# A change to a kernel

A Trainium2 kernel in raw Bass. Each change is traced through the code before it is run; then its result is given, and at the end why.

## The inputs

From the reference program:

~~~python
kernel_name = 'mk_sandwich_d1_jaxref_r8_51b853'
_drawn_inputs = setup_inputs
def setup_inputs(seed: int=0):
    np.random.seed(seed)
    _w = jnp.asarray
    def _L0_attn_setup():
        import jax, jax.numpy as jnp
        import numpy as np
        import math
        D_MODEL = 128
        NUM_HEADS = 16
        D_HEAD = D_MODEL // NUM_HEADS
        BATCH = 4
        SEQ = 256
        def _trunc_normal(key, shape, sd):
            return sd * jax.random.truncated_normal(key, -3.0, 3.0, shape, dtype=jnp.float32)
        key = jax.random.key(seed)
        kx, kq, kk, kv, ko = jax.random.split(key, 5)
        sd = (2.0 / (NUM_HEADS * D_HEAD + D_MODEL)) ** 0.5
        x = jax.random.normal(kx, (BATCH, SEQ, D_MODEL), dtype=jnp.float32)
        WQ = _trunc_normal(kq, (NUM_HEADS, D_HEAD, D_MODEL), sd)
        WK = _trunc_normal(kk, (NUM_HEADS, D_HEAD, D_MODEL), sd)
        WV = _trunc_normal(kv, (NUM_HEADS, D_HEAD, D_MODEL), sd)
        WO = _trunc_normal(ko, (NUM_HEADS, D_MODEL, D_HEAD), sd)
        return {'x': x, 'WQ': WQ, 'WK': WK, 'WV': WV, 'WO': WO}
    _L0_attn_in = _L0_attn_setup()
    def _L0_ffn_setup():
        import jax, jax.numpy as jnp
        import numpy as np
        E, D, F = (8, 128, 512)
        B, S = (4, 256)
        def _layernorm(x, g, b, eps=1e-05):
            mu = jnp.mean(x, axis=-1, keepdims=True)
            var = jnp.var(x, axis=-1, keepdims=True)
            return (x - mu) * jax.lax.rsqrt(var + eps) * g + b
        key = jax.random.key(seed)
        ks = jax.random.split(key, 5)
        return {'input_features': jax.random.normal(ks[0], (B, S, D), jnp.float32), 'centroids': jax.random.normal(ks[1], (E, D), jnp.float32) * 0.1, 'ln_g': jnp.ones((E, D), jnp.float32), 'ln_b': jnp.zeros((E, D), jnp.float32), 'w1': jax.random.normal(ks[2], (E, F, D), jnp.float32) * (1.0 / np.sqrt(D).astype(np.float32)), 'b1': jnp.zeros((E, F), jnp.float32), 'w2': jax.random.normal(ks[3], (E, D, F), jnp.float32) * (1.0 / np.sqrt(F).astype(np.float32)), 'b2': jnp.zeros((E, D), jnp.float32)}
    _L0_ffn_in = _L0_ffn_setup()
    _d = {'L0_attn_x': _L0_attn_in['x'], 'L0_attn_WQ': _L0_attn_in['WQ'], 'L0_attn_WK': _L0_attn_in['WK'], 'L0_attn_WV': _L0_attn_in['WV'], 'L0_attn_WO': _L0_attn_in['WO'], 'L0_ffn_centroids': _L0_ffn_in['centroids'], 'L0_ffn_ln_g': _L0_ffn_in['ln_g'], 'L0_ffn_ln_b': _L0_ffn_in['ln_b'], 'L0_ffn_w1': _L0_ffn_in['w1'], 'L0_ffn_b1': _L0_ffn_in['b1'], 'L0_ffn_w2': _L0_ffn_in['w2'], 'L0_ffn_b2': _L0_ffn_in['b2']}
    _x0 = _d['L0_attn_x']
    _d['L0_attn_x'] = jax.random.normal(jax.random.fold_in(jax.random.key(seed), 1), (16, 256, 128), dtype=_x0.dtype)
    del _x0
    return _d
def setup_inputs(seed=0):
    import zlib
    import numpy as np
    out = dict(_drawn_inputs(seed))
    spreads = {'L0_ffn_ln_g': (1.0, 0.2),
     'L0_ffn_ln_b': (0.0, 0.368),
     'L0_ffn_b1': (0.0, 0.375),
     'L0_ffn_b2': (0.0, 0.271)}
    factors = {}
    for name, (base, spread) in spreads.items():
        noise = np.random.default_rng([zlib.crc32(name.encode()), seed]).standard_normal(out[name].shape)
        drawn = base * np.exp(spread * noise) if base else spread * noise
        out[name] = jnp.asarray(drawn.astype(out[name].dtype))
    for name, factor in factors.items():
        out[name] = (out[name] * factor).astype(out[name].dtype)
    return out
~~~

## The kernel

This version passes the check below. Parts that the changes do not touch are left out, as marked.

~~~python
from contextlib import ExitStack
import numpy as np
import concourse.bass as bass
from concourse import mybir
ALU = mybir.AluOpType
ACT = mybir.ActivationFunctionType
AX_X = mybir.AxisListType.X
F32 = mybir.dt.float32
BF16 = mybir.dt.bfloat16
I32 = mybir.dt.int32
U32 = mybir.dt.uint32
P = 128
EPS = 1e-5
NEG = -1e30
class Nth:
# ... lines 16 to 19 left out
    def times(self, a, b=0):
        return a * self.k + b
    def turns(self, ring, a, b=0):
        return a * (self.k // ring) + b
    def slot(self, ring):
        return self.k % ring
    def follows(self, n):
        return self.k >= n
    def pick(self, table, width=1, step=1, b=0):
        at = self.times(step, b)
        return table[:, at:at + width]
def sandwich_kernel(nc, x, attn_w, w1x, w2t, b2, cent_t, out):
    B, SEQ, D = x.shape
    NH = 16
    DH = D // NH
    E = w1x.shape[0]
    F = w2t.shape[1] // E
    NT = B * SEQ // P
# ... lines 38 to 43 left out
    TOK, GATE, EPSV, BIAS, RSTD, GAIN = range(D, D + 6)
    ROW = D + 6
    CAP = (NT + 1) * P
    BASE = P * P
    assert (E - 1) * (NT + 1) + NT - P <= 2 * P
    assert D == P and SEQ == 2 * P and B % 2 == 0
    RING = 3
    UB, XR, OR, WR, ZR = 3, 14, 4, 4, 4
# ... lines 52 to 54 left out
    xs_dram = nc.dram_tensor("xs_rows", (E * CAP + P, ROW), F32, kind="Internal").ap()
    qk_dram = nc.dram_tensor("qk_parts", (RING, 2, 3, DH, NH, SEQ), BF16, kind="Internal").ap()
    with ExitStack() as ctx:
        def sb(name, shape, dt=F32):
            return ctx.enter_context(nc.sbuf_tensor(name, shape, dt))
# ... lines 60 to 63 left out
        wat = sb("wat", [P, 4, D])
        w1s = sb("w1s", [P, WR, FX])
        w2_tab = sb("w2_tab", [P, E * FC * D])
        b2_tab = sb("b2_tab", [P, E * D])
        cent = sb("cent", [P, E])
        ident = sb("ident", [P, P])
        identb = sb("identb", [P, P], BF16)
        causal = sb("causal", [P, 4, P], BF16)
        before = sb("before", [P, P])
        beforeb = sb("beforeb", [P, P], BF16)
# ... lines 74 to 81 stand in the diff
        vex = sb("vex", [P, NT])
        rsx = sb("rsx", [P, NT])
        nbx = sb("nbx", [P, NT])
        stx = sb("stx", [P, NT, 6])
        xn = sb("xn", [P, RING, 2, D])
# ... lines 87 to 100 left out
        on = sb("on", [P, 2, NH, DH])
        onT = sb("onT", [P, SEQ])
        yb = sb("yb", [P, RING, 2, D])
# ... lines 104 to 107 left out
        rs_y = sb("rs_y", [P, 2])
        ve_x2 = sb("ve_x2", [P, 2, 2])
        st_wo = sb("st_wo", [P, 6])
        mv_wo = sb("mv_wo", [P, 2])
        wo = sb("wo", [P, D])
        centc = sb("centc", [P, E])
        fT = sb("fT", [P, 2, P])
        aff = sb("aff", [P, NT, E])
        amax = sb("amax", [P, NT])
        amaxr = sb("amaxr", [P, NT])
        eneg = sb("eneg", [P, NT])
        down = sb("down", [P, E])
        steps = sb("steps", [P, NT])
        slots = sb("slots", [P, ST])
        starts = sb("starts", [P, E])
        hotk = sb("hotk", [P, NT, E])
        key = sb("key", [P, NT])
        hot = sb("hot", [P, NT, E], BF16)
        run = sb("run", [P, NT + 1, E], BF16)
        run0 = sb("run0", [P, E])
        rank = sb("rank", [P, NT, E])
# ... lines 129 to 135 stand in the diff
        ntile = sb("ntile", [P, 4, E])
        over = sb("over", [P, 2, ST, E])
        skip = sb("skip", [P, E])
        esel = sb("esel", [P, ST])
        rowf = sb("rowf", [P, 2, ST])
        eidx = sb("eidx", [P, ST], I32)
        rows_at = sb("rows_at", [P, ST], I32)
        def carve(table, *shapes):
            flat = table[:].rearrange("p a b c d -> p (a b c d)" if len(table.shape) == 5 else
                                      "p a b c -> p (a b c)" if len(table.shape) == 4 else "p a b -> p (a b)")
            at, views = 0, []
            for shape in shapes:
                n = int(np.prod(shape))
                view = flat[:, at:at + n]
                if len(shape) == 2:
                    view = view.rearrange("p (a b) -> p a b", b=shape[1])
                if len(shape) == 3:
                    view = view.rearrange("p (a b c) -> p a b c", b=shape[1], c=shape[2])
# ... lines 154 to 160 stand in the diff
        vez = sb("vez", [P, ZR])
        rsz = sb("rsz", [P, ZR])
        nbz = sb("nbz", [P, ZR])
        S = ps("S", [P, 2, 512])
# ... lines 165 to 167 left out
        MA = ps("MA", [P, 512])
        MB = ps("MB", [P, 512])
        names = ("w_attn w_cent w_ffn x_in x_next x_rest qzero kone ids_r consts pmem vmem vones "
# ... lines 171 to 184 stand in the diff
        out_s = [sem(f"out_s{p}") for p in range(OR)]
# ... lines 186 to 191 stand in the diff
            return vaug[:, p].rearrange("p t (a o j) n -> p (t a) o j n", o=2, j=4)
        NA = FC // 2
        def hidden(p, c):
# ... lines 195 to 197 left out
        def iterations(eng, step):
            for i in range(B + 4):
# ... lines 200 to 208 left out
        def expert(eng, t):
            return eng.value_load(t.pick(eidx)[0:1], min_val=0, max_val=E - 1)
# ... lines 211 to 213 left out
        def pad(eng, experts):
            for e in experts:
                end = eng.value_load(ends[0:1, e:e + 1], min_val=e * CAP, max_val=(e + 1) * CAP - P)
                eng.dma_start(xs_dram[bass.ds(end, P), :], fill[:, :]).then_inc(s["pads"], 16)
# ... lines 218 to 227 stand in the diff
                if b.follows(RING):
                    sp.wait_ge(aug_in[p], b.turns(RING, 96))
                sp.dma_start(qk_dram[p].rearrange("s c d h t -> (d h) (s c) t"), qkp[:, p]).then_inc(qk_w[p], 16)
            def parts_in(b):
                p = b.slot(RING)
                sp.wait_ge(qk_w[p], b.turns(RING, 16, 16))
                if b.follows(RING):
                    sp.wait_ge(s["st1_r"], b.times(NG, -NG * (RING - 1)))
                row = 0
                for n in (3, 2, 1):
                    rows = n * DH
                    sp.dma_start(qaug[row:row + rows, p], qk_dram[p, 0, 0:n].rearrange("c d h t -> (c d) h t"))\
                        .then_inc(aug_in[p], 16)
                    sp.dma_start(kaug[row:row + rows, p], qk_dram[p, 1, 3 - n:3].rearrange("c d h t -> (c d) h t"))\
                        .then_inc(aug_in[p], 16)
                    row += rows
            def shift(b, half):
                p = b.slot(RING)
                sp.wait_ge(s["sh_d"], b.times(2, half + 1))
                if b.follows(RING):
                    sp.wait_ge(s["st1_r"], b.times(NG, -NG * (RING - 1)))
                sp.dma_start(qaug[SHIFT:P, p, 8 * half:8 * half + 8].rearrange("c h (q t) -> c (h q) t", t=P),
                             nmT[:, p, half]).then_inc(sh_in[half], 16)
            parts_out(Nth(0))
            sp.wait_ge(s["qzero"], 1)
            sp.wait_ge(s["kone"], 1)
            parts_in(Nth(0))
            parts_out(Nth(1))
            sp.wait_ge(s["qzero"], 3)
            sp.wait_ge(s["kone"], 3)
            parts_in(Nth(1))
            shift(Nth(0), 0)
            def step(i):
# ... lines 261 to 268 left out
                if i.k <= UB or B + 1 - E + UB < i.k <= B:
                    e = i.k if i.k <= UB else i.k - (B + 1 - E)
                    sp.dma_start(w2_tab[:, e * FC * D:(e + 1) * FC * D], w2t[:, e * FC * D:(e + 1) * FC * D])\
                        .then_inc(s["w_ffn"], 16)
                if i.k == 0:
                    sp.dma_start(cent[:, :], cent_t).then_inc(s["w_cent"], 16)
                    sp.dma_start(b2_tab[:, :], b2.rearrange("(o e) d -> o (e d)", o=1).to_broadcast([P, E * D]))\
                        .then_inc(s["w_ffn"], 16)
            iterations(sp, step)
            sp.wait_ge(s["ends_d"], 1)
            pad(sp, range(0, E, 2))
            def w1_next(t):
                e = expert(sp, t)
                if t.follows(WR):
                    sp.wait_ge(s["h_r"], t.times(2, 2 - 2 * WR))
                    sp.wait_ge(s["ha_d"], t.times(1, 1 - WR))
                    sp.wait_ge(s["hd_d"], t.times(1, 1 - WR))
                sp.dma_start(w1s[:, t.slot(WR)], w1x[bass.ds(e, 1)].rearrange("o d f -> (o d) f"))\
                    .then_inc(w1_in[t.slot(WR)], 16)
            def rows_in(t):
                q = t.slot(XR)
                row = sp.value_load(t.pick(rows_at)[0:1], min_val=0, max_val=E * CAP)
                if t.follows(XR):
                    gone = t.plus(-XR)
                    sp.wait_ge(out_s[gone.slot(OR)], gone.turns(OR, 16, 16))
                sp.dma_start(xs[:, q], xs_dram[bass.ds(row, P), :]).then_inc(xs_in[q], 16)
            sp.wait_ge(s["rt"], 1)
# ... lines 296 to 303 stand in the diff
            w1_next(Nth(3))
            for t in range(ST):
                if t >= WR:
# ... lines 307 to 309 left out
            for p in range(OR):
                sp.wait_ge(out_s[p], 16 * len(range(p, ST, OR)))
        @block.gpsimd
        def _(pool):
            g = nc.gpsimd
            two_ones = float(np.array([0x3F803F80], np.uint32).view(np.float32)[0])
            g.memset(ident[:, :], 0.0).then_inc(s["pmem"], 1)
            g.memset(mhalf[:, :], -0.5).then_inc(s["consts"], 1)
            pool.wait_ge(s["pmem"], 1)
            g.affine_select(out=ident[:, :], in_=ident[:, :], compare_op=ALU.not_equal, fill=1.0, base=0,
                            pattern=[[-1, P]], channel_multiplier=1).then_inc(s["consts"], 1)
# ... lines 321 to 328 left out
            def low(b):
                p = b.slot(RING)
                pool.wait_ge(s["mid_d"], b.times(1, 1))
                if b.follows(RING):
                    pool.wait_ge(qk_w[p], b.turns(RING, 16))
                g.tensor_tensor(part(p, 2), res1[:, :, :], part(p, 1), op=ALU.subtract).then_inc(s["parts_d"], 1)
            def select(i, gr):
                v = p0[:, gr % 2, :, 0:P]
                pool.wait_ge(s["exp0"], i.times(NG, gr + 1))
                g.affine_select(out=v, in_=v, compare_op=ALU.is_ge, fill=0.0, base=0,
                                pattern=[[0, 4], [1, P]], channel_multiplier=-1).then_inc(s["sel0"], 1)
                pool.wait_ge(s["exp1"], i.times(NG, gr + 1))
                v = p1[:, gr % 2]
                g.affine_select(out=v, in_=v, compare_op=ALU.is_ge, fill=0.0, base=0,
                                pattern=[[0, 4], [1, P]], channel_multiplier=-1).then_inc(s["sel1"], 1)
            def power(b, n):
                pool.wait_ge(s["ln_ve"], b.times(2, n + 1))
# ... lines 346 to 366 stand in the diff
            g.memset(ones[:, :], 1.0).then_inc(s["consts"], 1)
            g.tensor_copy(identb[:, :], ident[:, :]).then_inc(s["consts"], 1)
            pool.wait_ge(s["pmem"], 3)
            g.affine_select(out=causal[:, :, :], in_=causal[:, :, :], compare_op=ALU.is_ge, fill=NEG, base=0,
                            pattern=[[0, 4], [-1, P]], channel_multiplier=1).then_inc(s["consts"], 1)
            g.affine_select(out=before[:, :], in_=before[:, :], compare_op=ALU.is_gt, fill=0.0, base=0,
                            pattern=[[1, P]], channel_multiplier=-1).then_inc(s["consts"], 1)
            g.memset(kaug[:, 1].bitcast(F32), two_ones).then_inc(s["kone"], 1)
# ... lines 375 to 381 stand in the diff
                g.iota(table[:, :], [[by, table.shape[-1]]], base=base, channel_multiplier=0,
                       allow_small_or_imprecise_dtypes=True).then_inc(s["consts"], 1)
            pool.wait_ge(s["consts"], 11)
            for table, by in ((run[:, 0], run0), (beforeb, before), (onesb, ones)):
                g.tensor_copy(table[:, :], by[:, :]).then_inc(s["consts"], 1)
            pool.wait_ge(s["ids_r"], 3)
            g.iota(fill[:, TOK:TOK + 1].bitcast(I32), [[0, 1]], base=NT * P, channel_multiplier=1).then_inc(s["ids_r"], 1)
# ... lines 389 to 395 stand in the diff
                if t:
                    select(t, 0)
                    select(t, 1)
                if ln:
                    power(ln, 0)
# ... lines 401 to 405 left out
                    scatter(last, 0)
                if ln:
# ... lines 408 to 415 stand in the diff
                    low(b)
            iterations(pool, step)
            def leave(t):
                p, q = t.slot(OR), t.slot(XR)
                pool.wait_ge(s["zo_d"], t.times(1, 1))
                g.indirect_dma_start(out=out.rearrange("b t d -> (b t) d"),
                                     out_offset=bass.IndirectOffsetOnAxis(ap=xs[:, q, TOK:TOK + 1].bitcast(U32), axis=0),
                                     in_=zo[:, p, :], in_offset=None, bounds_check=NT * P - 1, oob_is_err=False)\
                    .then_inc(out_s[p], 16)
            def power_z(t):
                p = t.slot(ZR)
                pool.wait_ge(s["ve_z"], t.times(1, 1))
                if t.follows(ZR):
# ... lines 429 to 437 left out
        def _(act):
            a = nc.scalar
            def xnT_out(b):
# ... lines 441 to 444 left out
                a.activation(xnT[:, p], MA[:, 0:SEQ], ACT.Copy).then_inc(s["xnT_d"], 1)
            def high(b):
                p = b.slot(RING)
                act.wait_ge(s["qk_r"], b.times(1, 1))
                if b.follows(RING):
                    act.wait_ge(qk_w[p], b.turns(RING, 16))
# ... lines 451 to 455 left out
            def shift_out(b, half):
# ... lines 457 to 460 left out
                a.activation(nmT[:, p, half], (MA, MB)[half][:, 0:P // 2].bitcast(BF16)[0:32, 0:P], ACT.Copy).then_inc(s["sh_d"], 1)
            def v_out(b):
# ... lines 463 to 468 left out
                src = MB[:, 0:SEQ].rearrange("p (g o j d) -> p g o j d", o=2, j=4, d=DH)
# ... lines 470 to 485 left out
            def onT_out(i):
                act.wait_ge(s["onT_r"], i.times(1, 1))
                if i.follows(1):
                    act.wait_ge(s["y_r"], i.times(1))
                a.activation(onT[:, :], MA[:, 0:SEQ], ACT.Copy).then_inc(s["onT_d"], 1)
            def y_out(i):
                act.wait_ge(s["y_r"], i.times(1, 1))
                if i.follows(RING):
                    act.wait_ge(s["x2_d"], i.times(1, 1 - RING))
                a.activation(yb[:, i.slot(RING)], MA[:, 0:SEQ].rearrange("p (t d) -> p t d", t=2), ACT.Copy).then_inc(s["y_d"], 1)
            def fT_out(i):
                act.wait_ge(s["fT_r"], i.times(1, 1))
                if i.follows(1):
                    act.wait_ge(s["ar_r"], i.times(1))
                a.activation(fT[:, :, :], MA[:, 0:SEQ].rearrange("p (t n) -> p t n", t=2), ACT.Copy).then_inc(s["fT_d"], 1)
            def affinities_and_ranks_out(n, ln, last):
                act.wait_ge(s["ar_r"], n.times(1, 1))
                if ln:
                    ins = a.activation(ln.pick(aff, 2, 2), MB[:, 0:2 * E].rearrange("p (t e) -> p t e", e=E), ACT.Copy)
                if last:
                    ins = a.activation(last.pick(rank, 2, 2), MB[:, 2 * E:4 * E].rearrange("p (t e) -> p t e", e=E), ACT.Copy)
                ins.then_inc(s["ar_d"], 1)
            def exp_negative(i):
                act.wait_ge(s["am_d"], i.times(1, 1))
                a.activation(i.pick(eneg, 2, 2), i.pick(amaxr, 2, 2), ACT.Exp, scale=-1.0).then_inc(s["ex_d"], 1)
            def normalise_x(b):
                n = next(n for n, (lo, hi) in enumerate(STATS) if lo <= 2 * b.k < hi)
# ... lines 513 to 519 stand in the diff
            for n in (0, 1):
                xnT_out(Nth(n))
                high(Nth(n))
# ... lines 523 to 529 left out
            def step(i):
                t, new, nxt, old, l2, ln, last = (at(i, n) for n in (0, 3, 1, -1, -2, -3, -4))
# ... lines 532 to 542 left out
                if ln:
                    fT_out(ln)
# ... lines 545 to 574 left out
            def normalise(t):
                q = t.slot(XR)
                act.wait_ge(xs_in[q], t.turns(XR, 16, 16))
                if t.follows(2):
                    act.wait_ge(s["xsT_r"], t.times(1, -1))
                a.activation(nh[:, t.slot(2)], xs[:, q, 0:D], ACT.Identity, scale=xs[:, q, GAIN:GAIN + 1],
                             bias=xs[:, q, BIAS:BIAS + 1]).then_inc(s["nh_d"], 1)
# ... lines 582 to 588 left out
            def enter(t):
                p = t.slot(2)
                act.wait_ge(w1_in[t.slot(WR)], t.turns(WR, 16, 16))
# ... lines 592 to 616 left out
        def _(pe):
# ... lines 618 to 649 left out
            def scores_by_query(b, gr, u):
                p = b.slot(RING)
                n = 3 * gr + u
                if n == 0:
                    pe.wait_ge(aug_in[p], b.turns(RING, 96, 96))
# ... lines 655 to 705 left out
            def transpose_o(i):
                take_m(1)
                pe.wait_ge(s["o_ev"], i.times(1, 1))
                for qb in (0, 1):
                    for half in (0, 1):
                        at = 2 * qb + half
                        last = nc.tensor.transpose(MB[:, at * P:(at + 1) * P], oT[:, half, qb * P:(qb + 1) * P], ident[:, :])
                last.then_inc(s["otr_r"], 1)
                m_free[1] = [("on_d", i.times(1, 1))]
            def transpose_on(i):
                take_m(0)
                pe.wait_ge(s["on_d"], i.times(1, 1))
                for qb in (0, 1):
                    last = nc.tensor.transpose(MA[:, qb * P:(qb + 1) * P], on[:, qb].rearrange("p h v -> p (h v)"), ident[:, :])
                last.then_inc(s["onT_r"], 1)
                m_free[0] = [("onT_d", i.times(1, 1))]
            def project_o(i):
                take_m(0)
                if i.k == 0:
                    pe.wait_ge(s["wo_d"], 1)
                for qb in (0, 1):
                    last = mm(MA[:, qb * P:(qb + 1) * P], onT[:, qb * P:(qb + 1) * P], wo[:, :], start=True, stop=True)
                last.then_inc(s["y_r"], 1)
                m_free[0] = [("y_d", i.times(1, 1))]
            def transpose_f(i):
# ... lines 731 to 737 stand in the diff
                take_m(1)
                pe.wait_ge(s["w_cent"], 16)
                mm(MB[:, 0:E], ones[:, :], cent[:, :], start=True, stop=True).then_inc(s["cm_r"], 1)
                m_free[1] = [("cm_d", 1)]
            def affinities_and_ranks(n, ln, last):
                take_m(1)
                if ln:
                    pe.wait_ge(s["fT_d"], ln.times(1, 1))
                    for t in (0, 1):
                        ins = mm(MB[:, t * E:(t + 1) * E], fT[:, t], centc[:, :], start=True, stop=True)
                if last:
                    pe.wait_ge(s["run_d"], last.times(2, 2))
                    rank_m = MB[:, 2 * E:4 * E].rearrange("p (t e) -> p t e", e=E)
                    mm(rank_m, beforeb[:, :], last.pick(hot, 2, 2), start=True, stop=False)
                    ins = mm(rank_m, onesb[:, :], last.pick(run, 2, 2), start=False, stop=True)
                ins.then_inc(s["ar_r"], 1)
                m_free[1] = [("ar_d", n.times(1, 1))]
# ... lines 755 to 770 left out
            def step(i):
                t, new, nxt, old, l2, ln, last = (at(i, n) for n in (0, 3, 1, -1, -2, -3, -4))
# ... lines 773 to 811 left out
            mm(MA[:, 0:E], onesb[:, :], run[:, NT], start=True, stop=True).then_inc(s["total_r"], 1)
# ... lines 813 to 815 left out
            def enter(t):
# ... lines 817 to 820 left out
                nc.tensor.transpose((MA, ST1[:, 0])[p][:, 0:P], nh[:, p], ident[:, :]).then_inc(s["xsT_r"], 1)
            def up(t):
                p = t.slot(2)
                pe.wait_ge(w1_in[t.slot(WR)], t.turns(WR, 16, 16))
# ... lines 825 to 831 left out
            def down_(t):
# ... lines 833 to 837 left out
                for c in range(FC):
                    if c == NA:
                        pe.wait_ge(s["hd_d"], t.times(1, 1))
                    last = mm((O[:, 0], MB)[p][:, 0:D], hs[:, p, c], w2_tab[:, bass.ds(e * (FC * D) + c * D, D)],
# ... lines 842 to 853 left out
        def _(dve):
# ... lines 855 to 857 left out
                v.memset(vgroups(p)[:, :, 1, :, 16 + DH:17 + DH], 1.0).then_inc(s["vones"], 1)
            def x_stats(n, k=None):
                lo, hi = STATS[n]
# ... lines 861 to 867 stand in the diff
                lo, hi = STATS[n]
                dve.wait_ge(s["st_x"], n + 1)
                for t in range(lo, hi):
                    last = v.bn_aggr(mvx[:, t], stx[:, t])
                last.then_inc(s["agg_x"], 1)
                dve.wait_ge(s["agg_x"], n + 1)
                v.tensor_scalar_add(vex[:, lo:hi], mvx[:, lo:hi, 1], EPS).then_inc(s["ve_x"], 1)
            v.memset(qaug[:, 0].bitcast(F32), 0.0).then_inc(s["qzero"], 1)
            dve.wait_ge(s["x_in"], 16)
            x_stats(0)
            x_variance(0)
            def x_bias(n):
                lo, hi = STATS[n]
                dve.wait_ge(s["rs_x"], n + 1)
                v.scalar_tensor_tensor(out=nbx[:, lo:hi], in0=mvx[:, lo:hi, 0], scalar=-1.0, in1=rsx[:, lo:hi],
                                       op0=ALU.mult, op1=ALU.mult).then_inc(s["nb_x"], 1)
# ... lines 884 to 890 stand in the diff
            def residue(b):
                dve.wait_ge(s["hi_d"], b.times(1, 1))
                if b.follows(1):
# ... lines 894 to 896 left out
            def maxima(b, gr, u):
# ... lines 898 to 904 left out
                v.tensor_reduce(dst, S[:, n % 2].rearrange("p (j n) -> p j n", j=k), op=ALU.max, axis=AX_X,
# ... lines 906 to 910 left out
            def shift_parts(b, half):
                p = b.slot(RING)
                src = nmf[:, p, 8 * half:8 * half + 8].rearrange("p h q -> p (h q)")
# ... lines 914 to 916 left out
                v.tensor_copy(nmp[:, p, half, 0], src).then_inc(s["nm_hi"], 1)
                dve.wait_ge(s["nm_hi"], b.times(2, half + 1))
                v.tensor_tensor(nmp[:, p, half, 1], src, nmp[:, p, half, 0], ALU.subtract).then_inc(s["nm_d"], 1)
            def divide(i):
                mo = MB[:, :].rearrange("p (h n) -> p h n", n=16)
                dve.wait_ge(s["otr_r"], i.times(1, 1))
                v.reciprocal(rden[:, :], mo[:, :, DH]).then_inc(s["rden_d"], 1)
                dve.wait_ge(s["rden_d"], i.times(1, 1))
                if i.follows(1):
                    dve.wait_ge(s["onT_r"], i.times(1))
                v.tensor_tensor(on[:, :, :, :].rearrange("p b h d -> p (b h) d"), mo[:, :, 0:DH],
                                rden[:, :].unsqueeze(2).to_broadcast([P, 2 * NH, DH]), ALU.mult).then_inc(s["on_d"], 1)
            def centre_wo(n):
                if n == 0:
                    v.bn_stats(st_wo[:, :], wat[:, 3]).then_inc(s["wo_st"], 1)
                if n == 1:
                    dve.wait_ge(s["wo_st"], 1)
                    v.bn_aggr(mv_wo[:, :], st_wo[:, :]).then_inc(s["wo_ag"], 1)
                if n == 2:
                    dve.wait_ge(s["wo_ag"], 1)
                    v.tensor_scalar(wo[:, :], wat[:, 3], mv_wo[:, 0:1], None, ALU.subtract).then_inc(s["wo_d"], 1)
            def centre_centroids():
                dve.wait_ge(s["cm_r"], 1)
                v.scalar_tensor_tensor(out=centc[:, :], in0=MB[:, 0:E], scalar=-1.0 / D, in1=cent[:, :],
                                       op0=ALU.mult, op1=ALU.add).then_inc(s["cm_d"], 1)
# ... lines 942 to 948 stand in the diff
                dve.wait_ge(s[("y_d", "x2_d")[n]], b.times(1, 1))
                for t in (0, 1):
                    last = v.bn_stats(st_ln[:, n, t], ln_src(b, n)(t))
                last.then_inc(s["ln_st"], 1)
            def ln_aggregate(b, n):
                dve.wait_ge(s["ln_st"], b.times(2, n + 1))
                if n and b.follows(2):
                    dve.wait_ge(s["ln_sh"], b.times(1, -1))
                for t in (0, 1):
                    last = v.bn_aggr(moments(b, n)[:, t], st_ln[:, n, t])
                last.then_inc(s["ln_ag"], 1)
            def ln_variance(b, n):
                dve.wait_ge(s["ln_ag"], b.times(2, n + 1))
                var = moments(b, n)[:, :, 1]
# ... lines 963 to 981 stand in the diff
                    dve.wait_ge(s["ar_d"], b.times(1, 1))
                    v.tensor_reduce(b.pick(amax, 2, 2), b.pick(aff, 2, 2), op=ALU.max, axis=AX_X).then_inc(s["chosen"], 1)
                    return
                dve.wait_ge(s["chosen"], b.times(4, n))
                if n == 1:
                    for t in (0, 1):
                        last = v.scalar_tensor_tensor(
                            out=b.pick(hotk, 1, 2, t).rearrange("p o e -> p (o e)"),
                            in0=b.pick(aff, 1, 2, t).rearrange("p o e -> p (o e)"),
                            scalar=b.pick(amax, 1, 2, t), in1=down[:, :], op0=ALU.is_equal, op1=ALU.mult)
                if n == 2:
                    last = v.tensor_reduce(b.pick(key, 2, 2), b.pick(hotk, 2, 2), op=ALU.max, axis=AX_X)
                if n == 3:
                    last = v.tensor_tensor(b.pick(hot, 2, 2), down[:, :].unsqueeze(1).to_broadcast([P, 2, E]),
                                           b.pick(key, 2, 2).unsqueeze(2).to_broadcast([P, 2, E]), ALU.is_equal)
                last.then_inc(s["chosen"], 1)
            def count(b, t):
                if t == 0:
                    dve.wait_ge(s["chosen"], b.times(4, 4))
                if t or b.follows(1):
                    dve.wait_ge(s["run_d"], b.times(2, t))
                v.tensor_tensor(b.pick(run, 1, 2, t + 1), b.pick(run, 1, 2, t), b.pick(hot, 1, 2, t), ALU.add)\
                    .then_inc(s["run_d"], 1)
# ... lines 1005 to 1025 stand in the diff
                    dve.wait_ge(s["ar_d"], b.times(1, 2))
                    v.tensor_tensor(b.pick(posw, 2, 2), b.pick(rank, 2, 2), b.pick(hot, 2, 2),
                                    ALU.mult).then_inc(s["pw_d"], 1)
                if n == 1:
                    dve.wait_ge(s["pw_d"], b.times(1, 1))
                    v.tensor_reduce(b.pick(posf, 2, 2), b.pick(posw, 2, 2), op=ALU.add, axis=AX_X).then_inc(s["pf_d"], 1)
                if n == 2:
                    dve.wait_ge(s["pf_d"], b.times(1, 1))
                    v.tensor_scalar(pos[:, b.slot(RING)], b.pick(posf, 2, 2), float(BASE), None, ALU.add).then_inc(s["pos_d"], 1)
            dve.wait_ge(s["rs_x"], 1)
            normalise_x(Nth(0))
            dve.wait_ge(s["x_next"], 16)
            x_stats(1)
            x_variance(1)
            v.memset(vaug[:, 0], 0.0).then_inc(s["vmem"], 1)
# ... lines 1041 to 1049 left out
            dve.wait_ge(s["x_rest"], 16)
# ... lines 1051 to 1147 left out
            def link(ins):
                chain[0] += 1
                ins.then_inc(s["tl"], 1)
                dve.wait_ge(s["tl"], chain[0])
            dve.wait_ge(s["total_r"], 1)
            v.tensor_scalar(ends[:, :], MA[:, 0:E], float(BASE), None, ALU.add).then_inc(s["ends_d"], 1)
# ... lines 1154 to 1171 left out
            v.tensor_scalar(rows_at[:, :], rowf[:, 1], float(E * CAP), None, ALU.min).then_inc(s["rt"], 1)
# ... lines 1173 to 1175 left out
            def relu(t):
                p = t.slot(2)
                dve.wait_ge(w1_in[t.slot(WR)], t.turns(WR, 16, 16))
# ... lines 1179 to 1184 left out
            def add_bias(t):
# ... lines 1186 to 1188 left out
                v.tensor_tensor(zb[:, p], (O[:, 0], MB)[p][:, 0:D], b2_tab[:, bass.ds(e * D, D)], ALU.add).then_inc(s["zb_d"], 1)
            def residual(t):
# ... lines 1191 to 1194 left out
                v.scalar_tensor_tensor(out=zf[:, z], in0=zb[:, p], scalar=xs[:, q, GATE:GATE + 1], in1=xs[:, q, 0:D],
                                       op0=ALU.mult, op1=ALU.add).then_inc(s["zf_d"], 1)
            def statistics(t):
                dve.wait_ge(s["zf_d"], t.times(1, 1))
                v.bn_stats(stz[:, t.slot(2)], zf[:, t.slot(ZR)]).then_inc(s["st_z"], 1)
# ... lines 1200 to 1207 left out
            def z_bias(t):
                z = t.slot(ZR)
                dve.wait_ge(s["rs_z"], t.times(1, 1))
                v.scalar_tensor_tensor(out=nbz[:, z:z + 1], in0=mvz[:, z, 0:1], scalar=-1.0, in1=rsz[:, z:z + 1],
                                       op0=ALU.mult, op1=ALU.mult).then_inc(s["nb_z"], 1)
            def add_x(t):
                p, q = t.slot(2), t.slot(XR)
                dve.wait_ge(s["zn_d"], t.times(1, 1))
                if t.follows(OR):
                    dve.wait_ge(out_s[t.slot(OR)], t.turns(OR, 16))
                v.tensor_tensor(zo[:, t.slot(OR)], zn[:, p], xs[:, q, 0:D], ALU.add).then_inc(s["zo_d"], 1)
# ... lines 1219 to 1237 left out
def kernel(L0_attn_x, L0_attn_WQ, L0_attn_WK, L0_attn_WV, L0_attn_WO, L0_ffn_centroids, L0_ffn_ln_g, L0_ffn_ln_b,
# ... lines 1239 to 1254 left out
    ins, args = {}, {}
    for name, value in arrays.items():
        value = np.ascontiguousarray(value)
        ins[f"in_{name}"] = value
        args[name] = nc.dram_tensor(f"in_{name}", value.shape, mybir.dt.from_np(value.dtype), kind="ExternalInput").ap()
# ... lines 1260 to 1262 left out
~~~

## The check

Each version is built for the chip and then run in the instruction-level simulator with its race detector on. The run must end, and the outputs must be finite and agree with the reference within bounds. A version can fail by a data race, a semaphore race, a deadlock, NaN or inf, wrong values, a read of memory that it has not written, or a refusal by the build. The simulator fills memory that was never written with NaN and refuses most reads of bytes that still belong to an earlier tile.

## Change 1, to the kernel above

~~~diff
--- before.py
+++ after.py
@@ -74,8 +74,7 @@
         ones = sb("ones", [P, P])
         onesb = sb("onesb", [P, P], BF16)
         mhalf = sb("mhalf", [P, NT])
-        x_all = sb("x_all", [P, NT, D])
-        pay = sb("pay", [P, RING, 2, ROW])
+        x_all = sb("x_all", [P, NT, ROW])
         fill = sb("fill", [P, ROW])
         fill_at = sb("fill_at", [P, 1], I32)
         mvx = sb("mvx", [P, NT, 2])
@@ -129,7 +128,6 @@
         posw = sb("posw", [P, NT, E])
         posf = sb("posf", [P, NT])
         pos = sb("pos", [P, RING, 2], I32)
-        tokid = sb("tokid", [P, NT], I32)
         cnt = sb("cnt", [P, E])
         ends = sb("ends", [P, E], I32)
         above = sb("above", [P, E, NT])
@@ -154,7 +152,7 @@
                 views.append(view)
                 at += n
             return views
-        (xs,) = carve(x_all, (XR, ROW))
+        xs = x_all[:, 0:XR]
         nh, nT, hs, zb, zf, zn, zo = carve(vaug, (2, D), (2, P), (2, FC, P), (2, D), (ZR, D), (2, D), (OR, D))
         stz = sb("stz", [P, 2, 6])
         mvz = sb("mvz", [P, ZR, 2])
@@ -171,14 +169,13 @@
                  "st_x agg_x ve_x rs_x nb_x xn_r xnT_r xnT_d qk_r hi_d r1_d mid_d parts_d "
                  "v_r v_d s_r red nm_hi nm_d shT_r sh_d st0_r st1_r exp0 exp1 sel0 sel1 pv o_ev "
                  "otr_r rden_d on_d onT_r onT_d y_r y_d "
-                 "ln_st ln_ag ln_ve ln_rs x2_d fT_r wo_st wo_ag wo_d cm_r cm_d am_d fT_d ar_r ar_d id_in "
+                 "ln_st ln_ag ln_ve ln_rs x2_d fT_r wo_st wo_ag wo_d cm_r cm_d am_d fT_d ar_r ar_d "
                  "ln_sh chosen ex_d al_p al_d run_d pw_d pf_d pos_d total_r tl ends_d rt pads "
                  "nh_d xsT_r nT_d h_r ha_d hd_d z_r zb_d zf_d st_z agg_z ve_z rs_z nb_z zn_d zo_d").split()
         s = {n: sem(n) for n in names}
         qk_w = [sem(f"qk_w{p}") for p in range(RING)]
         aug_in = [sem(f"aug_in{p}") for p in range(RING)]
         sh_in = [sem(f"sh_in{h}") for h in (0, 1)]
-        FIRST_SCAT = (UB + 1 - 2) % RING
         scat = [sem(f"scat{p}") for p in range(RING)]
         w1_in = [sem(f"w1_in{p}") for p in range(WR)]
         xs_in = [sem(f"xs_in{p}") for p in range(XR)]
@@ -186,6 +183,11 @@
         STATS = [(0, 2), (2, 2 * RING), (2 * RING, 4 * RING), (4 * RING, NT // 2 + 2 * RING), (NT // 2 + 2 * RING, NT)]
         block = ctx.enter_context(nc.Block())
         LAST = B - 1
+        def x_row(b, t):
+            return x_all[:, b.times(2, t), 0:D]
+        def x_field(b, n, width=1):
+            field = x_all[:, b.times(2):b.times(2) + 2, n:n + width]
+            return field if width > 1 else field.rearrange("p t o -> p (t o)")
         def part(p, c):
             return qkp[:, p, c:6 - c:5 - 2 * c, :]
         def vgroups(p):
@@ -218,10 +220,10 @@
         @block.sync
         def _(sp):
             xv = x.rearrange("b (t p) d -> p (b t) d", p=P)
-            sp.dma_start(x_all[:, 0:2, :], xv[:, 0:2, :]).then_inc(s["x_in"], 16)
+            sp.dma_start(x_all[:, 0:2, 0:D], xv[:, 0:2, :]).then_inc(s["x_in"], 16)
             sp.dma_start(wat[:, :, :], attn_w.rearrange("k p n -> p k n")).then_inc(s["w_attn"], 16)
-            sp.dma_start(x_all[:, 2:2 * RING, :], xv[:, 2:2 * RING, :]).then_inc(s["x_next"], 16)
-            sp.dma_start(x_all[:, 2 * RING:NT, :], xv[:, 2 * RING:NT, :]).then_inc(s["x_rest"], 16)
+            sp.dma_start(x_all[:, 2:2 * RING, 0:D], xv[:, 2:2 * RING, :]).then_inc(s["x_next"], 16)
+            sp.dma_start(x_all[:, 2 * RING:NT, 0:D], xv[:, 2 * RING:NT, :]).then_inc(s["x_rest"], 16)
             def parts_out(b):
                 p = b.slot(RING)
                 sp.wait_ge(s["parts_d"], b.times(1, 1))
@@ -296,8 +298,8 @@
             w1_next(Nth(0))
             w1_next(Nth(1))
             for p in range(RING):
-                sp.wait_ge(scat[p], 32 * len(range(p, B, RING)) + 16 * (p == FIRST_SCAT))
-            sp.wait_ge(s["pads"], 16 * E)
+                sp.wait_ge(scat[p], 32 * len(range(p, B, RING)))
+            sp.wait_ge(s["pads"], 16 * (E + 1))
             for t in range(LEAD):
                 rows_in(Nth(t))
             w1_next(Nth(2))
@@ -346,21 +348,17 @@
                 if n == 0:
                     ins = g.tensor_tensor(rs_y[:, :], ve_y[:, :], mhalf[:, 0:2], op=ALU.pow)
                 else:
-                    ins = g.tensor_tensor(pay[:, b.slot(RING), :, RSTD:RSTD + 2], ve_x2[:, :, :],
+                    ins = g.tensor_tensor(x_field(b, RSTD, 2), ve_x2[:, :, :],
                                           mhalf[:, 0:4].rearrange("p (t n) -> p t n", n=2), op=ALU.pow)
                 ins.then_inc(s["ln_rs"], 1)
-            def number(b):
-                pool.wait_ge(s["x2_d"], b.times(1, 1))
-                g.tensor_copy(pay[:, b.slot(RING), :, TOK].bitcast(I32), b.pick(tokid, 2, 2)).then_inc(s["id_in"], 1)
             def scatter(b, t):
                 p = b.slot(RING)
                 if t == 0:
                     pool.wait_ge(s["ln_sh"], b.times(1, 1))
-                    pool.wait_ge(s["id_in"], b.times(1, 1))
                     pool.wait_ge(s["al_d"], b.times(1, 1))
                     pool.wait_ge(s["pos_d"], b.times(1, 1))
                 g.indirect_dma_start(out=xs_dram, out_offset=bass.IndirectOffsetOnAxis(ap=pos[:, p, t:t + 1].bitcast(U32), axis=0),
-                                     in_=pay[:, p, t, :], in_offset=None).then_inc(scat[p], 16)
+                                     in_=x_all[:, b.times(2, t), :], in_offset=None).then_inc(scat[p], 16)
             low(Nth(0))
             g.memset(causal[:, :, :], 0.0).then_inc(s["pmem"], 1)
             g.memset(before[:, :], 1.0).then_inc(s["pmem"], 1)
@@ -375,7 +373,7 @@
             g.memset(kaug[:, 2].bitcast(F32), two_ones).then_inc(s["kone"], 1)
             low(Nth(1))
             power_x(2)
-            g.iota(tokid[:, :], [[P, NT]], base=0, channel_multiplier=1).then_inc(s["ids_r"], 1)
+            g.iota(x_all[:, :, TOK].bitcast(I32), [[P, NT]], base=0, channel_multiplier=1).then_inc(s["ids_r"], 1)
             g.memset(fill[:, :], 0.0).then_inc(s["ids_r"], 1)
             g.iota(fill_at[:, :], [[0, 1]], base=E * CAP, channel_multiplier=1).then_inc(s["ids_r"], 1)
             for table, by, base in ((down, -1, E), (steps, P, 0), (slots, 1, 0), (starts, CAP, -BASE), (run0, CAP // P, -P)):
@@ -389,7 +387,7 @@
             g.memset(fill[:, EPSV:EPSV + 1], 1.0).then_inc(s["ids_r"], 1)
             pool.wait_ge(s["ids_r"], 5)
             g.indirect_dma_start(out=xs_dram, out_offset=bass.IndirectOffsetOnAxis(ap=fill_at[:, 0:1].bitcast(U32), axis=0),
-                                 in_=fill[:, :], in_offset=None).then_inc(scat[FIRST_SCAT], 16)
+                                 in_=fill[:, :], in_offset=None).then_inc(s["pads"], 16)
             low(Nth(2))
             def step(i):
                 t, ln, last = at(i, 0), at(i, -2), at(i, -4)
@@ -408,8 +406,6 @@
                     power(ln, 1)
                 if last:
                     scatter(last, 1)
-                if ln:
-                    number(ln)
                 if i.k < 2:
                     power_x(i.k + 3)
                 if b := at(i, 3):
@@ -513,7 +509,7 @@
                 act.wait_ge(s["nb_x"], n - 1)
                 act.wait_ge(s["xnT_r"], b.times(1, 1 - RING))
                 for t in (0, 1):
-                    src = b.pick(x_all, 1, 2, t).rearrange("p o d -> p (o d)")
+                    src = x_row(b, t)
                     last = a.activation(xn[:, b.slot(RING), t], src, ACT.Identity, scale=b.pick(rsx, 1, 2, t),
                                         bias=b.pick(nbx, 1, 2, t))
                 last.then_inc(s["xn_r"], 1)
@@ -731,7 +727,7 @@
                 take_m(0)
                 pe.wait_ge(s["x2_d"], i.times(1, 1))
                 for t in (0, 1):
-                    last = nc.tensor.transpose(MA[:, t * P:(t + 1) * P], pay[:, i.slot(RING), t, 0:D], ident[:, :])
+                    last = nc.tensor.transpose(MA[:, t * P:(t + 1) * P], x_row(i, t), ident[:, :])
                 last.then_inc(s["fT_r"], 1)
                 m_free[0] = [("fT_d", i.times(1, 1))]
             def centroid_sums():
@@ -861,7 +857,7 @@
                 if k is not None:
                     lo, hi = lo + k, min(lo + k + 1, hi)
                 for t in range(lo, hi):
-                    ins = v.bn_stats(stx[:, t], x_all[:, t])
+                    ins = v.bn_stats(stx[:, t], x_all[:, t, 0:D])
                     if t == STATS[n][1] - 1:
                         ins.then_inc(s["st_x"], 1)
             def x_variance(n):
@@ -884,7 +880,7 @@
             def normalise_x(b):
                 p = b.slot(RING)
                 for t in (0, 1):
-                    src = b.pick(x_all, 1, 2, t).rearrange("p o d -> p (o d)")
+                    src = x_row(b, t)
                     last = v.tensor_scalar(xn[:, p, t], src, b.pick(mvx, 1, 2, t)[:, :, 0], b.pick(rsx, 1, 2, t),
                                            ALU.subtract, ALU.mult)
                 last.then_inc(s["xn_r"], 1)
@@ -942,7 +938,7 @@
             def ln_src(b, n):
                 if n == 0:
                     return lambda t: yb[:, b.slot(RING), t]
-                return lambda t: pay[:, b.slot(RING), t, 0:D]
+                return lambda t: x_row(b, t)
             def moments(b, n):
                 return mv_x2[:, b.slot(2)] if n else mv_y[:, :]
             def ln_stats(b, n):
@@ -963,19 +959,16 @@
                 if n == 0:
                     last = v.tensor_scalar_add(ve_y[:, :], var, EPS)
                 else:
-                    v.tensor_scalar(pay[:, b.slot(RING), :, EPSV], var, EPS, EPS * EPS, ALU.mult, ALU.add)
+                    v.tensor_scalar(x_field(b, EPSV), var, EPS, EPS * EPS, ALU.mult, ALU.add)
                     v.tensor_scalar_add(ve_x2[:, :, 0], var, EPS)
                     last = v.tensor_scalar(ve_x2[:, :, 1], var, 1.0 + EPS, EPS * EPS, ALU.mult, ALU.add)
                 last.then_inc(s["ln_ve"], 1)
             def add_y(b):
                 p = b.slot(RING)
                 dve.wait_ge(s["ln_rs"], b.times(2, 1))
-                if b.follows(RING) or p == FIRST_SCAT:
-                    dve.wait_ge(scat[p], b.turns(RING, 32, 16 * (p == FIRST_SCAT)))
                 for t in (0, 1):
-                    last = v.scalar_tensor_tensor(out=pay[:, p, t, 0:D], in0=yb[:, p, t], scalar=rs_y[:, t:t + 1],
-                                                  in1=b.pick(x_all, 1, 2, t).rearrange("p o d -> p (o d)"),
-                                                  op0=ALU.mult, op1=ALU.add)
+                    last = v.scalar_tensor_tensor(out=x_row(b, t), in0=yb[:, p, t], scalar=rs_y[:, t:t + 1],
+                                                  in1=x_row(b, t), op0=ALU.mult, op1=ALU.add)
                 last.then_inc(s["x2_d"], 1)
             def choose(b, n):
                 if n == 0:
@@ -1005,21 +998,20 @@
             def scale_max(b):
                 dve.wait_ge(s["chosen"], b.times(4, 1))
                 dve.wait_ge(s["ln_rs"], b.times(2, 2))
-                v.tensor_tensor(b.pick(amaxr, 2, 2), b.pick(amax, 2, 2), pay[:, b.slot(RING), :, RSTD],
+                v.tensor_tensor(b.pick(amaxr, 2, 2), b.pick(amax, 2, 2), x_field(b, RSTD),
                                 ALU.mult).then_inc(s["am_d"], 1)
             def alphas(b, n):
                 if n == 0:
                     dve.wait_ge(s["ex_d"], b.times(1, 1))
                     v.scalar_tensor_tensor(out=b.pick(eneg, 2, 2), in0=b.pick(eneg, 2, 2), scalar=1.0,
-                                           in1=pay[:, b.slot(RING), :, RSTD], op0=ALU.add, op1=ALU.mult)\
+                                           in1=x_field(b, RSTD), op0=ALU.add, op1=ALU.mult)\
                         .then_inc(s["al_p"], 1)
                 else:
                     dve.wait_ge(s["al_p"], b.times(1, 1))
-                    v.reciprocal(pay[:, b.slot(RING), :, GATE], b.pick(eneg, 2, 2)).then_inc(s["al_d"], 1)
+                    v.reciprocal(x_field(b, GATE), b.pick(eneg, 2, 2)).then_inc(s["al_d"], 1)
             def ln_shift(b):
-                row = pay[:, b.slot(RING)]
                 dve.wait_ge(s["ln_rs"], b.times(2, 2))
-                v.scalar_tensor_tensor(out=row[:, :, BIAS], in0=moments(b, 1)[:, :, 0], scalar=-1.0, in1=row[:, :, GAIN],
+                v.scalar_tensor_tensor(out=x_field(b, BIAS), in0=moments(b, 1)[:, :, 0], scalar=-1.0, in1=x_field(b, GAIN),
                                        op0=ALU.mult, op1=ALU.mult).then_inc(s["ln_sh"], 1)
             def place(b, n):
                 if n == 0:
~~~

### Trace

1. The diff, hunk by hunk.
   - `x_all` widens from `[P, NT, D]` to `[P, NT, ROW]`; `pay` is dropped.
   - `tokid` is dropped.
   - `xs` becomes `x_all[:, 0:XR]`.
   - Semaphore `id_in` and the constant `FIRST_SCAT` go.
   - Helpers `x_row` and `x_field` are added.
   - The three x loads target columns `0:D`.
   - The final `scat` wait loses its 16; `pads` is waited to `16 * (E + 1)`.
   - `power` writes RSTD and GAIN into `x_all`; `number` and its wait go; `scatter` reads `x_all` rows.
   - Token ids are an iota into `x_all[:, :, TOK]`.
   - The fill scatter increments `pads`.
   - `normalise_x` (both engines), `transpose_f`, `x_stats`, `ln_src`, `ln_variance`, `scale_max`, `alphas` and `ln_shift` change their addresses.
   - `add_y` works in place and drops its `scat` wait.

2. Shapes. B = 16, SEQ = 256, so NT = 32; D = 128, ROW = 134; TOK to GAIN are columns 128 to 133. `x_row(Nth(15), 1)` is tile 31, the last. `xs` is `[P, 14, 134]`, matching the old carved `(XR, ROW)` view. SBUF shrinks: 768 bytes per partition are added, while `pay` gave back 3216 and `tokid` 128.

3. Is `x_field` legal? Width 2 gives `[P, 2, 2]`, the shape of `ve_x2`. Width 1 gives `[P, 2, 1]`, then `"p t o -> p (t o)"`: steps 134 and 1, with the last count 1. As an address pattern this is two elements 134 apart, which is representable. Whether the builder folds that unit dimension is not printed, so no verdict rests on it.

4. Can the token iota collide with the x loads? The iota writes column 128 of every tile; the loads write columns 0 to 127, so the bytes are disjoint. A detector that used bounding ranges might object. In the old kernel, however, `EPSV` of both `pay` tiles was written while PE could still read `pay[..., t, 0:D]` for `transpose_f`, both following `x2_d`; the strided write spans tile 1's columns. That version passes, so interleaved columns are told apart.

5. Are all 134 columns written before a scatter reads them?
   - TOK: the iota increments `ids_r`, and Pool executes `pool.wait_ge(s["ids_r"], 5)` before any loop scatter. Three increments come from the iota, the `fill` memset and `fill_at`, and two from the TOK and EPSV writes, so 5 requires all.
   - Columns `0:D`: `add_y`, before `ln_sh`.
   - EPSV: `ln_variance`, an earlier DVE write on the path to `ln_sh`.
   - RSTD and GAIN: `power`, through `ln_rs`, which `ln_shift` waits for.
   - BIAS: `ln_sh`. GATE: `al_d`.
   `scatter` waits for `ln_sh`, `al_d` and `pos_d`. The missing `id_in` wait therefore costs no initialization.

6. Does in-place `add_y` overwrite x too early? Each output element uses the same element of `in1`, so the streams are identical. The normalization read of b precedes `xn_r`, which feeds the transpose, attention, `y_r`, `y_d`, the layer-norm statistics and finally `ln_rs`, for which `add_y` waits. The first statistics on DVE precede `st_x` and the normalization. The load of later tiles is covered by `dve.wait_ge(s["x_rest"], 16)`. This closes.

7. Does phase two overwrite rows 0 to 13 too early? `rows_in` follows `sp.wait_ge(scat[p], 32 * len(range(p, B, RING)))`. The counts are 6, 5 and 5 batches, so the thresholds are 192, 160 and 160, the totals of two scatters per batch. The transpose read feeds affinities and `al_d`, which precede the scatter. RSTD, GAIN and BIAS are finished too. This closes.

8. Does moving the fill increment break `pads`? E = 8: eight pad DMAs give 128 and the fill scatter 16, so 144 equals `16 * (E + 1)`. The wait asks for the complete sum, so mixed early increments from concurrent DMAs cannot satisfy it. The fill rows start at `E * CAP`; every pad stops at or before that row.

9. Which other memory used the removed DVE wait? For b = 3, p = 0, the old line waited for `scat[0] >= 32`, both scatters of batch 0. For b = 5, p = 2, it waited for `scat[2] >= 48`: the fill plus both scatters of batch 2. That protected `pay[:, p]`, now gone. The same completion also preceded `place(b, 2)` on DVE:
   `v.tensor_scalar(pos[:, b.slot(RING)], ...)`.
   `pos` is still `[P, RING, 2]`.

10. Run `pos` by hand. Batch 0 writes slot 0 and increments `pos_d`. Pool issues two indirect DMAs whose offsets are `pos[:, 0, 0:1]` and `pos[:, 0, 1:2]`; completion goes to `scat[0]`. Batch 3 writes slot 0 again. Batch 6 overwrites batch 3's offsets, and batch 15 overwrites batch 12's. What orders the old DMA's offset read before the new write?

11. `place` waits for `ar_d`, `pw_d` and `pf_d`. These cover ranks, the product and the reduction; none is a scatter completion. `pos_d` runs from DVE to Pool, the wrong direction for reuse. The only in-loop `scat` wait printed was the deleted one; the remaining one is on SP, after the loop.

12. Could the Pool queue supply the order? `scale_max` waits for `ln_rs` from a Pool `power` issued after old scatters. That establishes that Pool had reached past their issue, not that their DMAs completed. The Trainium skill's DMA page says the ordering an author has is the completion semaphore, and only its full increment. Pool generates software descriptors, so the offset may be consumed before the bytes move; the Trainium skill does not say when an indirect DMA releases its offset operand. If the read counts as Pool's, the `ln_rs` path could close it; if it belongs to the DMA, nothing does.

13. Could another ring have lost protection? `yb` is guarded by `x2_d` in `y_out`, and `mv_x2` by `ln_sh` in `ln_aggregate`. `aff`, `rank`, `posf` and `eneg` are indexed by tile without reuse. Only `pos` remains.

14. Weighing: the payload move, fill accounting and final reuse all close. The offset ring keeps three slots yet loses the only printed completion wait covering its reuse. The first such pair is batch 0's scatter reading `pos[:, 0]` against `place(Nth(3), 2)`. The likely failure is a data race there, with the release time of the offset operand as the main uncertainty. No semaphore cycle or unwritten payload field appears.

Verdict before the run: it fails with a data race (chance of passing: 39 in 100).

### Result

The version failed with a data race.

~~~text
RaceCondition: Single-core race (core 0)
WRITE(pos) without proper synchronization with prior op READ(pos) that updates scat0 to 16, but this WRITE only waited on scat0 >= 0.
Prior Instruction I-1781 :  PL DMACopy out=[dt.float32@xs_rows_set:[[134, 33920], [1, 134]]] in=[dt.float32@x_all_set:[[4288, 128], [1, 134]], dt.uint32@pos_set:[[6, 128], [1, 1]], R[Pool_last_index_1779]] queue=qPoolDynamic mode=Copy oob_is_err=True cce_op=AluOpType.bypass single_packet=False ant_dge_precooked=False  update:S[scat0]+=16
Current Instruction I-9856 : DVE TensorScalarPtr wait:S[pf_d]>=4 out=[dt.int32@pos_set:[[6, 128], [1, 2]]] in=[dt.float32@posf_set+6:[[32, 128], [1, 2]], 16384] op0=AluOpType.add reverse0=False op1=AluOpType.bypass reverse1=False apply_transpose=False is_tensor_scalar_addr=False is_scalar_tensor_tensor=False is_tensor_tensor_scan=False negate_second_output=False  update:S[pos_d]++1
~~~

## Trying a fix

Step 10 found this fault. Prior READ(pos), I-1781, is batch 0's t = 0 scatter, taking scat0 to 16; I-9856, the current write waiting for pf_d>=4, is place(Nth(3), 2), reusing slot 0 with scat0 >= 0. Giving every tile its own offset column removes the reuse.

~~~diff
--- before.py
+++ after.py
@@ -128,5 +128,5 @@
         posw = sb("posw", [P, NT, E])
         posf = sb("posf", [P, NT])
-        pos = sb("pos", [P, RING, 2], I32)
+        pos = sb("pos", [P, NT], I32)
         cnt = sb("cnt", [P, E])
         ends = sb("ends", [P, E], I32)
@@ -358,5 +358,5 @@
                     pool.wait_ge(s["al_d"], b.times(1, 1))
                     pool.wait_ge(s["pos_d"], b.times(1, 1))
-                g.indirect_dma_start(out=xs_dram, out_offset=bass.IndirectOffsetOnAxis(ap=pos[:, p, t:t + 1].bitcast(U32), axis=0),
+                g.indirect_dma_start(out=xs_dram, out_offset=bass.IndirectOffsetOnAxis(ap=b.pick(pos, 1, 2, t).bitcast(U32), axis=0),
                                      in_=x_all[:, b.times(2, t), :], in_offset=None).then_inc(scat[p], 16)
             low(Nth(0))
@@ -1024,5 +1024,5 @@
                 if n == 2:
                     dve.wait_ge(s["pf_d"], b.times(1, 1))
-                    v.tensor_scalar(pos[:, b.slot(RING)], b.pick(posf, 2, 2), float(BASE), None, ALU.add).then_inc(s["pos_d"], 1)
+                    v.tensor_scalar(b.pick(pos, 2, 2), b.pick(posf, 2, 2), float(BASE), None, ALU.add).then_inc(s["pos_d"], 1)
             dve.wait_ge(s["rs_x"], 1)
             normalise_x(Nth(0))
~~~

Batch b writes columns 2b and 2b + 1 of pos, and its two scatters read those columns after pos_d, so no later batch overwrites an offset. The table takes 128 bytes per partition instead of 24, less than the change freed. The payload columns are not reused before the final scat waits. The main risk is a second race in the rest of the run, which the stop at batch 3 hid; a pass is likely. Chance of passing: 84 in 100.

The patched version stopped with an error in the simulator.

~~~text
RuntimeError: Attempt to update semaphore #177 pads but it's being used by a software dma
~~~

### A second try, on top of the first

The run shows that the pos race is gone and that a fault it hid now shows. The message names semaphore #177, pads: an update was attempted while a software DMA was using it. It names no instruction. Change 1 moved the increment of the fill scatter, an indirect DMA that Pool issues, from scat[FIRST_SCAT] to pads. pad also increments pads, from plain DMAs; pad(sp, range(0, E, 2)) issues four of them on the sync engine. The sum 16 * (E + 1) = 144 is arithmetically right, but the semaphore mixes the two kinds of DMA. The passing kernel kept fill on a scat semaphore with Pool's other scatters. A repair must keep software increments off pads while SP still waits for fill. A dedicated semaphore in place of the dropped id_in does so without restoring FIRST_SCAT or its counts.

~~~diff
--- before.py
+++ after.py
@@ -170,5 +170,5 @@
                  "v_r v_d s_r red nm_hi nm_d shT_r sh_d st0_r st1_r exp0 exp1 sel0 sel1 pv o_ev "
                  "otr_r rden_d on_d onT_r onT_d y_r y_d "
-                 "ln_st ln_ag ln_ve ln_rs x2_d fT_r wo_st wo_ag wo_d cm_r cm_d am_d fT_d ar_r ar_d "
+                 "ln_st ln_ag ln_ve ln_rs x2_d fT_r wo_st wo_ag wo_d cm_r cm_d am_d fT_d ar_r ar_d fill_w "
                  "ln_sh chosen ex_d al_p al_d run_d pw_d pf_d pos_d total_r tl ends_d rt pads "
                  "nh_d xsT_r nT_d h_r ha_d hd_d z_r zb_d zf_d st_z agg_z ve_z rs_z nb_z zn_d zo_d").split()
@@ -300,5 +300,6 @@
             for p in range(RING):
                 sp.wait_ge(scat[p], 32 * len(range(p, B, RING)))
-            sp.wait_ge(s["pads"], 16 * (E + 1))
+            sp.wait_ge(s["pads"], 16 * E)
+            sp.wait_ge(s["fill_w"], 16)
             for t in range(LEAD):
                 rows_in(Nth(t))
@@ -388,5 +389,5 @@
             pool.wait_ge(s["ids_r"], 5)
             g.indirect_dma_start(out=xs_dram, out_offset=bass.IndirectOffsetOnAxis(ap=fill_at[:, 0:1].bitcast(U32), axis=0),
-                                 in_=fill[:, :], in_offset=None).then_inc(s["pads"], 16)
+                                 in_=fill[:, :], in_offset=None).then_inc(s["fill_w"], 16)
             low(Nth(2))
             def step(i):
~~~

Only the fill scatter increments fill_w, once by 16, and pads returns to the eight plain pad DMAs and 128. SP waits for both before rows_in, so no read of the spare rows precedes their write. The semaphore total equals the original, since id_in is gone. The remaining risk is a race in the second phase, where xs now lies directly over x_all; the scat waits appear to cover it. Chance of passing: 88 in 100.

The patched version passed the check.

The run confirms that both errors are gone and the outputs agree, on the simulator and not on a chip. The patch cures both faults; it gives up three reused offset slots and the shared count on `pads`. "A repair must keep software increments off pads" is too strong: issuing every pad from Pool as well would also end the mixing, untested. That eight plain DMAs feed `pads` rests partly on left-out lines.

## Why change 1 failed

The rule that decides the first fault comes from the message: the offset read of an indirect DMA counts as open until the DMA's own semaphore. Before the change the `scat` wait in `add_y`, written for `pay`, stood earlier on DVE than `place` and so covered `pos` too.

The rule for the second comes from the next message: a semaphore that a software DMA is using takes no update from elsewhere. Keeping fill on `scat[FIRST_SCAT]` had met it.

On a chip the outcome of the first fault is unclear. `scale_max` waits through `ln_rs` for a Pool `power` issued after that scatter, but the Trainium skill does not say when an indirect DMA releases its offset operand. Neither fault was run there.

The trace in hindsight. Steps 9 to 11 decided the first failure: the deleted `scat` wait also covered `pos`, and the first reuse is batch 0 against batch 3. Step 12 left open whether the offset read ends with Pool or with the DMA; the message settles it for the checker, on the DMA. Step 3's doubt about the unit dimension is settled too, since the version built and ran. Step 8 was wrong to clear the move of the fill increment, and step 14 repeated it: the sum 144 is right, but the kind of DMA behind each increment was not asked. The patched version passed only once fill had its own semaphore.

To carry over. When a completion wait is removed, list every other buffer whose reuse it ordered, offset tables of indirect DMAs included; here the offset read stays open until the DMA's own semaphore. When an increment moves to another semaphore, check which kind of DMA already updates it as well as the sum.
